# A change to a kernel

A Trainium2 kernel in raw Bass. Each change is traced through the code before it is run; then its result is given, and at the end why.

## The inputs

From the reference program:

~~~python
kernel_name = 'mk_gnn_ffn_d1_gnn_r8_6712c6'
~~~

The reference program's inputs, by name, type and shape:

~~~text
x: float32 [12500, 256]
src: int32 [200000]
dst: int32 [200000]
edge_weight: float32 [200000]
L0_gnn_W: float32 [256, 256]
L0_gnn_b: float32 [256]
L0_ffn_W_gat: float32 [256, 16]
L0_ffn_att_src: float32 [4, 4]
L0_ffn_att_dst: float32 [4, 4]
L0_ffn_b_gat: float32 [16]
L0_ffn_ln_gamma: float32 [16]
L0_ffn_ln_beta: float32 [16]
L0_ffn_W1: float32 [4, 256, 512]
L0_ffn_b1: float32 [4, 512]
L0_ffn_W2: float32 [4, 512, 256]
L0_ffn_b2: float32 [4, 256]
L0_ffn_edge_index: int32 [2, 131072]
~~~

## The kernel

This version passes the check below. Parts that the changes do not touch are left out, as marked.

~~~python
from contextlib import ExitStack
import concourse.bass as bass
from concourse import mybir
F32 = mybir.dt.float32
BF16 = mybir.dt.bfloat16
I32 = mybir.dt.int32
ALU = mybir.AluOpType
ACT = mybir.ActivationFunctionType
AX_X = mybir.AxisListType.X
ds = bass.ds
P = 128
NODES = 12500
FEAT = 256
TILES = -(-NODES // P)
# ... lines 15 to 17 left out
CH = 7
CHUNKS = TILES // CH
# ... lines 20 to 22 left out
GT = 4
GROUPS = -(-ETILES // GT)
# ... lines 25 to 27 left out
RING = 8
HALVES = FEAT // P
GEDGES = 131072
GCOLS = GEDGES // P
KEY_SHIFT = 14
KEY_TOP = 1 << 28
HCOLS = 32
HPIECES = GCOLS // HCOLS
HEADS, EXPERTS = 4, 4
HID = 2 * FEAT
HE = HEADS * EXPERTS
FB = HID // P
# ... lines 40 to 46 stand in the diff
SLOPE = 0.2
class Shared:
    pass
class Count:
    def __init__(self, eng, sem, start=0):
        self.eng, self.sem, self.n = eng, sem, start
    def inc(self, ins):
        self.n += 1
        return ins.then_inc(self.sem, 1)
    def done(self, ins):
        self.inc(ins)
        self.eng.wait_ge(self.sem, self.n)
def build(nc, x, src, dst, edge_weight, W, b, W_gat, att_src, att_dst, b_gat, gamma, beta,
# ... lines 60 to 66 left out
    m.row_dram = dram("row_dram", (NPAD, ROWF))
    m.adst_dram = dram("adst_dram", (NPAD, HEADS))
    m.adst_first = dram("adst_first", (GEDGES, HEADS))
    m.state_dram = dram("state_dram", (GEDGES, STATE))
    with ExitStack() as top:
        def sem(name):
            return top.enter_context(nc.semaphore(name))
# ... lines 74 to 78 left out
        m.eps = keep("eps", [P, 1])
# ... lines 80 to 84 left out
        m.last_pos = keep("last_pos", [P, TILES], I32)
        m.has_edges = keep("has_edges", [P, TILES])
        m.node_row = keep("node_row", [P, TILES, ROWF])
# ... lines 88 to 92 left out
            def sb(name, shape, dt=F32):
                return part1.enter_context(nc.sbuf_tensor(name, shape, dt))
# ... lines 95 to 105 left out
        m.w1 = keep("w1", [P, HALVES, EXPERTS, HID])
# ... lines 107 to 114 left out
def layernorm_and_plan(nc, sem, x, src, dst, ew, feats, m):
    with ExitStack() as ctx:
        def sb(name, shape, dt):
            return ctx.enter_context(nc.sbuf_tensor(name, shape, dt))
# ... lines 119 to 129 left out
        ge = sb("ge", [P, GROUPS], F32)
# ... lines 131 to 143 left out
        s_past = sem("a_past")
# ... lines 145 to 155 left out
        def _(sp):
# ... lines 157 to 164 left out
            def load(c, k):
                sp.dma_start(xin[:, k, :, :], x_tiles[:, ds(c * CH, CH), :]).then_inc(s_xin[k], 16)
            def store(c, k, n):
                sp.wait_ge(s_norm, n)
                sp.dma_start(f_tiles[:, ds(c * CH, CH), :], xout[:, k, :, :]).then_inc(s_out[k], 16)
# ... lines 170 to 175 left out
            for k in range(2):
# ... lines 177 to 180 left out
                else:
                    sp.dma_start(xin[:, k, 0:CH - 1, :], x_tiles[:, c * CH:FULL_TILES, :]).then_inc(s_xin[k], 16)
                    sp.wait_ge(s_clear, 1)
                    sp.dma_start(xin[0:LAST_ROWS, k, CH - 1, :], x[FULL_TILES * P:NODES, :]).then_inc(s_xin[k], 16)
            for k in range(2):
                store(CHUNKS - 2 + k, k, CHUNKS - 1 + k)
            for k in range(2):
                sp.wait_ge(s_out[k], 16 * (CHUNKS // 2))
        @block.gpsimd
        def _(pool):
# ... lines 191 to 197 left out
            pool.memset(m.eps[:], LN_EPS).then_inc(s_const, 1)
# ... lines 199 to 205 left out
            pool.affine_select(out=last_sel[:], in_=last_sel[:], compare_op=ALU.not_equal, fill=1.0,
                               base=1 - P, pattern=[[0, P]], channel_multiplier=1).then_inc(s_const, 1)
        @block.scalar
        def _(act):
            act.wait_ge(s_const, 1)
            with act.Fori(0, CHUNKS // 2) as i:
                for k in range(2):
                    act.wait_ge(s_var, i * 2 + (k + 1))
                    act.activation(rstd[:, k, :], mv[:, k, :, 1], ACT.Sqrt, bias=m.eps[:, 0:1]).then_inc(s_std, 1)
        @block.vector
        def _(v):
# ... lines 217 to 220 left out
            for n, t in enumerate((m.dst_t, m.src_t, m.ew_t)):
# ... lines 222 to 224 left out
                v.sem_inc(s_ev, 1)
# ... lines 226 to 244 left out
            v.sem_inc(s_ev, 1)
# ... lines 246 to 259 left out
            v.sem_inc(s_ev, 1)
            def normalise(i, k, last=False):
# ... lines 262 to 267 left out
                v.sem_inc(s_past, 1)
# ... lines 269 to 272 left out
                v.reciprocal(rstd[:, k, :], rstd[:, k, :]).then_inc(s_v, 1)
# ... lines 274 to 288 left out
            v.wait_ge(s_norm, CHUNKS - 2)
            v.memset(xin[:, 1, CH - 1, :], 0.0).then_inc(s_clear, 1)
            normalise(CHUNKS // 2 - 1, 1, last=True)
            v.wait_ge(s_norm, CHUNKS)
# ... lines 293 to 310 left out
def weighted_sums(nc, sem, feats, edge_index, x, W, b, W_gat, m):
    XS = 4
    with ExitStack() as ctx:
        def sb(name, shape, dt=F32):
            return ctx.enter_context(nc.sbuf_tensor(name, shape, dt))
        def pb(name, cols=512):
            return ctx.enter_context(nc.psum_tensor(name, [P, cols], F32))
        rows = sb("rows", [P, RING, GT, FEAT])
        idx = sb("idx", [P, 2, RING, GT], I32)
# ... lines 320 to 343 left out
        s_got = [sem(f"b_gathered{k}") for k in range(RING)]
        s_past = sem("b_past")
# ... lines 346 to 352 left out
        s_a = sem("b_scalar")
# ... lines 354 to 376 left out
        def _(sp):
# ... lines 378 to 382 left out
            with sp.Fori(1, full_rounds + 1) as i:
                for k in range(RING):
                    sp.wait_ge(s_got[k], i * (16 * GT))
                    sp.sem_inc(s_ready, 1)
            for k in range(left):
                sp.wait_ge(s_got[k], (full_rounds + 1) * 16 * GT)
                sp.sem_inc(s_ready, 1)
        @block.gpsimd
        def _(pool):
            def indices(i, half):
# ... lines 393 to 395 left out
                pool.sem_inc(s_past, 1)
            def gather(k, half):
                for j in range(GT):
                    pool.indirect_dma_start(rows[:, k, j, :], None, feats,
                                            bass.IndirectOffsetOnAxis(ap=idx[:, half, k, j:j + 1], axis=0)
                                            ).then_inc(s_got[k], 16)
            def refill(i, k, half):
                end = pool.value_load(m.group_end[0:1, ds(i * RING + (k - RING), 1)], min_val=1, max_val=STEPS)
                pool.wait_ge(s_mm, end)
                pool.sem_inc(s_past, 1)
# ... lines 406 to 417 left out
            c.inc(pool.affine_select(out=shift_dn[:], in_=shift_dn[:], compare_op=ALU.not_equal, fill=1.0,
                                     base=1, pattern=[[-1, P]], channel_multiplier=1))
# ... lines 420 to 433 left out
        def _(act):
# ... lines 435 to 440 left out
            def tile(j, r):
# ... lines 442 to 448 left out
                if not real or 2 <= j < TILES + 2:
                    n = j - 2
                    if not real or n >= 2:
                        act.wait_ge(s_x1o[par], j * 8 - (16 + 8 * par))
                        act.sem_inc(s_past, 1)
                    act.activation(x1[:, par, :], psX[:, 0:FEAT], ACT.Copy, accum_out=m.mean[:, ds(n, 1)]
                                   ).then_inc(s_a, 1)
                    act.wait_ge(s_a, j * 2 - 3)
                    act.sem_inc(s_past, 1)
                    act.mul(m.mean[:, ds(n, 1)], m.mean[:, ds(n, 1)], -1.0 / FEAT).then_inc(s_a, 1)
                    act.dma_start(m.x1_dram.rearrange("(t p) f -> t p f", p=P)[ds(n, 1), :, :].rearrange(
                        "t p f -> p (t f)"), x1[:, par, :]).then_inc(s_x1o[par], 16)
                    act.wait_ge(s_a, j * 2 - 2)
                    act.sem_inc(s_past, 1)
# ... lines 463 to 474 left out
            act.sem_inc(s_evac, 1)
# ... lines 476 to 550 left out
        def _(v):
            c = Count(v, s_s)
            def one_hots(s, r, first=False):
# ... lines 554 to 556 left out
                v.tensor_scalar(rel[:, r, :], m.dst_t[:, ds(g * GT, GT)], m.step_base[:, ds(s, 1)], None,
                                ALU.subtract).then_inc(s_rel, 1)
# ... lines 559 to 605 left out
            def sort_piece(n, buf):
# ... lines 607 to 617 left out
                if 9 <= n < PIECES - 1:
                    v.sem_inc(s_turn, 1)
                return buf
            def sort_end(buf):
# ... lines 622 to 629 left out
                v.sem_inc(s_turn, 1)
# ... lines 631 to 647 left out
def attention_terms(nc, sem, att_src, att_dst, m):
    with ExitStack() as ctx:
        def sb(name, shape, dt=F32):
            return ctx.enter_context(nc.sbuf_tensor(name, shape, dt))
# ... lines 652 to 672 left out
        def _(act):
            act.activation(std[:], m.rstd[:], ACT.Sqrt, bias=m.eps[:, 0:1], scale=1.0 / FEAT).then_inc(s_std, 1)
# ... lines 675 to 680 left out
        def _(v):
# ... lines 682 to 686 left out
            c.done(v.tensor_tensor(m.node_row[:, :, 0:HE], m.node_row[:, :, 0:HE],
                                   m.rstd[:, :, None].to_broadcast([P, TILES, HE]), ALU.mult))
            v.wait_ge(s_att, 32)
            for q, o in enumerate((m.node_row[:, :, HE:ROWF], m.node_dst[:])):
                c.done(v.tensor_tensor(prod[:, q, :, :], m.node_row[:, :, 0:HE],
                                       att[:, q:q + 1, :].to_broadcast([P, TILES, HE]), ALU.mult))
                c.done(v.tensor_reduce(o, prod[:, q, :, :].rearrange("p t (h e) -> p t h e", e=EXPERTS), AX_X,
                                       ALU.add))
                v.sem_inc(s_row, 1)
def late_experts(nc, sem, ctx, m, name, first, pairs):
    def sb(what, shape):
        return ctx.enter_context(nc.sbuf_tensor(f"{name}_{what}", shape, F32))
    def pb(what, shape):
        return ctx.enter_context(nc.psum_tensor(f"{name}_{what}", shape, F32))
    lane = Shared()
# ... lines 702 to 708 left out
    psY = pb("ps_y_turned", [P, HALVES, N2])
    s_x, s_yn, s_ty, s_yt = (sem(f"{name}_{w}") for w in ("x_loaded", "normed", "y_turned", "yt_ready"))
    s_l1 = sem(f"{name}_layer1")
    s_hid = sem(f"{name}_hidden_ready")
    s_l2 = sem(f"{name}_layer2")
# ... lines 714 to 720 stand in the diff
        def normalise(n):
            act.wait_ge(s_x, n * 16 + 16)
            act.sem_inc(s_past, 1)
            for t in range(2):
                q = act.activation(yn[:, t, :], xl[:, t, :], ACT.Identity,
                                   scale=m.rstd[:, ds((first + n) * 2 + t, 1)],
                                   bias=m.shift[:, ds((first + n) * 2 + t, 1)])
# ... lines 728 to 731 left out
        def hidden(e):
            n = u * EXPERTS + e
            for q in range(2):
# ... lines 735 to 737 left out
                for f in range(2):
                    t = act.activation(hid[:, e % 2, 2 * q + f, :], psL[(e % 2) * 2 + q][:, f, :], ACT.Gelu,
                                       bias=m.b1c[:, e, 2 * q + f:2 * q + f + 1])
                t.then_inc(s_hid, 1)
        def store(e):
# ... lines 743 to 747 left out
            act.dma_start(m.y_dram.rearrange("(t p) e f -> p t e f", p=P)[:, ds((first + u) * 2, 2), e, :],
                          yo[:, e % 2, :, :]).then_inc(s_st[e % 2], 16)
        if u is None:
            for s, start in ((s_hid, 4), (s_l2, 2), (s_yo, 2)):
                act.sem_inc(s, start)
            for s in s_st:
                act.sem_inc(s, 16)
# ... lines 755 to 757 left out
            return
        hidden(0)
        if more:
            load(u + 1)
        hidden(1)
# ... lines 763 to 775 stand in the diff
            for t in range(2):
                for h in range(HALVES):
                    q = pe.transpose(psY[:, h, t * P:(t + 1) * P], yn[:, t, h * P:(h + 1) * P], m.ident[:])
            q.then_inc(s_ty, 1)
        def layer1(e):
# ... lines 781 to 783 left out
            for q in range(2):
                pe.wait_ge(s_hid, n * 2 + (q + 1))
                for f in range(2):
                    for h in range(HALVES):
                        t = pe.matmul(psL[(e % 2) * 2 + q][:, f, :],
                                      m.w1[:, h, e, (2 * q + f) * P:(2 * q + f + 1) * P],
# ... lines 790 to 807 left out
        if more:
# ... lines 809 to 814 left out
    def scalar(act, start, stop):
        if start == 0:
            scalar_pair(act, None, True)
        if start < min(stop, pairs - 1):
            with act.Fori(start, min(stop, pairs - 1)) as u:
                scalar_pair(act, u, True)
        if stop == pairs:
            scalar_pair(act, pairs - 1, False)
    def tensor(pe, start, stop):
        if start == 0:
            tensor_pair(pe, None, True)
        if start < min(stop, pairs - 1):
            with pe.Fori(start, min(stop, pairs - 1)) as u:
                tensor_pair(pe, u, True)
        if stop == pairs:
            tensor_pair(pe, pairs - 1, False)
# ... lines 831 to 837 stand in the diff
        def sb(name, shape, dt):
            return ctx.enter_context(nc.sbuf_tensor(name, shape, dt))
        GB, SLOTS = 16, 4
        BATCHES = GCOLS // GB
        WEIGHT_LOADS = HALVES + FB + 2 * EXPERTS
        w1, w2, b1c, b2r = m.w1, m.w2, m.b1c, m.b2r
# ... lines 844 to 848 left out
        got = sb("got", [P, SLOTS, GB, STATE], F32)
        idx = sb("d_idx", [P, SLOTS, GB], I32)
        lo = sb("lo", [P, GCOLS], BF16)
        hi = sb("hi", [P, GCOLS], BF16)
        hot_lo = sb("hot_lo", [P, HCOLS, P], BF16)
        hot_hi = sb("hot_hi", [P, HCOLS, TILES], BF16)
        di = hot_lo[:].rearrange("p a b -> p (a b)").bitcast(I32)[:, 0:2 * GCOLS].rearrange("p (n j) -> p n j", n=2)
        iota_b = sb("iota_b", [P, P], BF16)
        zero_b = sb("zero_b", [P, P], BF16)
        before = sb("before", [P, P], F32)
# ... lines 859 to 861 left out
        sidx = sb("sidx", [P, 2, CH], I32)
        sdat = sb("sdat", [P, 2, CH, HEADS], F32)
# ... lines 864 to 873 left out
        s_got = [sem(f"d_gathered{k}") for k in range(SLOTS)]
        s_past = sem("d_past")
        s_mv = [sem(f"d_moved{k}") for k in range(SLOTS)]
        s_v, s_hh, s_hm = sem("d_count_vector"), sem("d_hot"), sem("d_hist")
# ... lines 878 to 881 left out
        def _(sp):
            sp.dma_start(di[:, 0, :], edge_index[1, :].rearrange("(p j) -> p j", p=P)).then_inc(s_ei, 16)
            for k in range(HALVES):
                sp.dma_start(w1[:, k, :, :], W1[:, k * P:(k + 1) * P, :].rearrange("e p n -> p e n")).then_inc(s_w, 16)
            for k in range(FB):
                sp.dma_start(w2[:, k, :, :], W2[:, k * P:(k + 1) * P, :].rearrange("e p n -> p e n")).then_inc(s_w, 16)
            for e in range(EXPERTS):
                sp.dma_start(b2r[:, e, :], b2[e:e + 1, :].to_broadcast([P, FEAT])).then_inc(s_w, 16)
# ... lines 890 to 892 left out
            def move(i, k):
                sp.wait_ge(s_got[k], i * (16 * GB) + 16 * GB)
                sp.dma_start(m.states[:, ds(i * (SLOTS * GB) + k * GB, GB), :], got[:, k, :, :]
                             ).then_inc(s_mv[k], 16)
# ... lines 897 to 899 left out
            for k in range(SLOTS):
                sp.wait_ge(s_mv[k], 16 * (BATCHES // SLOTS))
        @block.gpsimd
        def _(pool):
# ... lines 904 to 912 left out
            def batch(i, k, first=False):
                if not first:
                    pool.wait_ge(s_mv[k], i * 16)
                pool.tensor_copy(idx[:, k, :], m.src_sorted[:, ds(i * (SLOTS * GB) + k * GB, GB)]
                                 ).then_inc(s_pi, 1)
                pool.wait_ge(s_pi, i * SLOTS + (k + 1))
                pool.sem_inc(s_past, 1)
                for j in range(GB):
                    pool.indirect_dma_start(got[:, k, j, 0:ROWF], None, m.row_dram,
                                            bass.IndirectOffsetOnAxis(ap=idx[:, k, j:j + 1], axis=0)
                                            ).then_inc(s_got[k], 16)
# ... lines 924 to 929 left out
            def spread(i, k, first=False):
                if not first:
                    pool.wait_ge(s_sc[k], i * (16 * CH))
                pool.tensor_copy(sidx[:, k, :], m.first_pos[:, ds((i * 2 + k) * CH, CH)])
                pool.tensor_copy(sdat[:, k, :, :], m.node_dst[:, ds((i * 2 + k) * CH, CH), :]).then_inc(s_sd, 1)
                pool.wait_ge(s_sd, i * 2 + (k + 1))
                pool.sem_inc(s_past, 1)
# ... lines 937 to 945 left out
            for k in range(2):
                pool.wait_ge(s_sc[k], 16 * CH * (CHUNKS // 2))
        @block.scalar
        def _(act):
# ... lines 950 to 953 left out
            def hidden(n, e, first=False):
                for q in range(2):
# ... lines 956 to 958 left out
                    for f in range(2):
                        t = act.activation(hid[:, e % 2, 2 * q + f, :], psL[(e % 2) * 2 + q][:, f, :], ACT.Gelu,
                                           bias=b1c[:, e, 2 * q + f:2 * q + f + 1])
# ... lines 962 to 966 left out
            def pair(i, k, first=False, last=False):
                for e in range(EXPERTS):
                    hidden(i * EXPERTS + e, e, first=first and e < 2)
                    if e == 0 and not last:
                        load(i + 2, k)
                    if e >= 1:
                        store(i * EXPERTS + (e - 1), e - 1, i)
                    elif not first:
                        store(i * EXPERTS - 1, EXPERTS - 1, i - 1)
# ... lines 976 to 988 left out
        def _(pe):
# ... lines 990 to 1021 left out
            def pair(i, k, first=False):
                for e in range(EXPERTS):
                    if e == 2 and not (isinstance(i, int) and i == EARLY_PAIRS - 1):
                        turn(i + 1)
                    layer1(i, k, i * EXPERTS + e, e, first=first and e < 2)
                    if e >= 1:
                        layer2(i * EXPERTS + (e - 1), e - 1, first=first and e < 3)
                    elif not first:
                        layer2(i * EXPERTS - 1, EXPERTS - 1)
            def count(q):
                pe.wait_ge(s_hh, q + 1)
                for j in range(HCOLS):
                    t = pe.matmul(psC[:, 0:TILES], hot_lo[:, j, :], hot_hi[:, j, :], start=False, stop=False)
                t.then_inc(s_hm, 1)
            turn(0)
            pair(0, 0, first=True)
            with pe.Fori(0, HLOOP) as u:
                for k in range(2):
                    count(u * 2 + k)
                    pair(u * 2 + (k + 1), (k + 1) % 2)
# ... lines 1042 to 1045 left out
            with pe.Fori(HLOOP, (EARLY_PAIRS - 1) // 2 - 1) as u:
                for k in range(2):
                    pair(u * 2 + (k + 1), (k + 1) % 2)
            pair(EARLY_PAIRS - 2, 1)
            pair(EARLY_PAIRS - 1, 0)
            layer2(EARLY_PAIRS * EXPERTS - 1, EXPERTS - 1)
        @block.vector
        def _(v):
            c = Count(v, s_v)
            v.wait_ge(s_ei, 16)
            c.done(v.tensor_scalar(di[:, 1, :], di[:, 0, :], P - 1, None, ALU.bitwise_and))
            c.done(v.tensor_copy(lo[:], di[:, 1, :]))
            c.done(v.tensor_scalar(di[:, 1, :], di[:, 0, :], 7, None, ALU.arith_shift_right))
# ... lines 1059 to 1072 stand in the diff
                    v.wait_ge(s_st[e], i * 16)
                v.tensor_tensor(yo[:, e, :, :], psO[e % 2][:], b2r[:, e:e + 1, :].to_broadcast([P, 2, FEAT]),
                                ALU.add).then_inc(s_yo, 1)
            def normalise(i, k):
                v.wait_ge(s_x[k], (i // 2) * 16 + 16 if isinstance(i, int) else i * 8 + (16 - 8 * k))
                if not isinstance(i, int) or i >= 1:
                    v.wait_ge(s_ty, i)
                for t in range(2):
                    o = v.tensor_scalar(yn[:, t, :], xd[:, k, t, :], m.mean[:, ds(i * 2 + t, 1)],
                                        m.rstd[:, ds(i * 2 + t, 1)], ALU.subtract, ALU.mult)
                o.then_inc(s_yn, 1)
# ... lines 1084 to 1090 stand in the diff
                for e in range(EXPERTS):
                    if e == 3 and between:
                        between()
# ... lines 1094 to 1099 stand in the diff
                v.sem_inc(s_cnt, 1)
                v.wait_ge(s_hm, HPIECES + 2)
                c.done(v.tensor_copy(tot[:], psC[:, P:P + TILES]))
                c.done(v.tensor_tensor_scan(pos[:, 0, :], m.ones[:, 0:TILES], tot[:], 0.0, ALU.mult, ALU.add))
                c.done(v.tensor_tensor(pos[:, 0, :], pos[:, 0, :], tot[:], ALU.subtract))
                c.done(v.tensor_tensor(pos[:, 0, :], pos[:, 0, :], psC[:, 2 * P:2 * P + TILES], ALU.add))
                c.inc(v.tensor_scalar(m.has_edges[:], cnt[:], 0.5, None, ALU.is_gt))
                c.done(v.tensor_tensor(pos[:, 1, :], pos[:, 0, :], cnt[:], ALU.add))
                c.done(v.tensor_scalar(cnt[:], m.has_edges[:], -4.0 * GEDGES, 4.0 * GEDGES, ALU.mult, ALU.add))
                c.inc(v.tensor_tensor(m.first_pos[:], pos[:, 0, :], cnt[:], ALU.add))
                c.done(v.scalar_tensor_tensor(m.last_pos[:], pos[:, 1, :], -1.0, cnt[:], ALU.add, ALU.add))
# ... lines 1111 to 1124 stand in the diff
                    pair(u * 2 + (k + 1), 1 - k)
            pair(EARLY_PAIRS - 2, 1)
            pair(EARLY_PAIRS - 1, 0)
def segment_softmax(nc, sem, m):
    with ExitStack() as ctx:
        def sb(name, shape, dt=F32):
            return ctx.enter_context(nc.sbuf_tensor(name, shape, dt))
# ... lines 1132 to 1136 left out
        tail = sb("tail", [P, 2, ROWF])
        tail_t = sb("tail_t", [ROWF, 2, P])
        carried = sb("carried", [ROWF, P + 1])
        cin = sb("cin", [P, 2, ROWF])
# ... lines 1141 to 1143 left out
        lane = late_experts(nc, sem, ctx, m, "scan", EARLY_PAIRS, SCAN_PAIRS)
        s_ad, s_af = sem("e_adst"), sem("e_adst_first")
        s_v, s_t, s_a, s_ask, s_go = sem("e_vector"), sem("e_turned"), sem("e_scalar"), sem("e_ask_pe"), sem("e_ask_act")
# ... lines 1147 to 1149 left out
        mx = states[:, :, ROWF:STATE]
# ... lines 1151 to 1163 left out
        def _(act):
            lane.scalar(act, 0, 2)
            act.wait_ge(s_go, 1)
            act.activation(decay[:], decay[:], ACT.Exp).then_inc(s_a, 1)
            act.activation(by_head(states[:, :, HE:ROWF]), e[:], ACT.Exp).then_inc(s_a, 1)
            act.wait_ge(s_go, 2)
            act.activation(tail[:, 1, 0:HEADS], tail[:, 1, 0:HEADS], ACT.Exp).then_inc(s_a, 1)
            lane.scalar(act, 2, SCAN_PAIRS)
            lane.wait_stored(act, SCAN_PAIRS)
        @block.tensor
        def _(pe):
            lane.tensor(pe, 0, 1)
            for n, w in enumerate((HEADS, ROWF)):
                pe.wait_ge(s_ask, 2 * n + 1)
                for k in range(2):
                    t = pe.transpose(psT[0:w, k * P:(k + 1) * P], tail[:, k, 0:w], m.ident[:])
                t.then_inc(s_t, 1)
# ... lines 1181 to 1188 stand in the diff
            def carry(n, w, start, op0, op1):
                v.sem_inc(s_ask, 1)
                v.wait_ge(s_t, 2 * n + 1)
                c.done(v.tensor_copy(tail_t[0:w, :, :], psT[0:w, 0:2 * P].rearrange("p (k n) -> p k n", k=2)))
                c.inc(v.memset(carried[0:w, 0:1], start))
                c.done(v.tensor_tensor_scan(carried[0:w, 1:P + 1], tail_t[0:w, 1, :], tail_t[0:w, 0, :], start,
                                            op0, op1))
                v.sem_inc(s_ask, 1)
# ... lines 1197 to 1203 left out
            for h in range(HEADS):
                c.inc(v.tensor_tensor_scan(adst[:, :, h], m.seg_keep[:], adst[:, :, h], 0.0, ALU.mult, ALU.add))
            c.inc(v.tensor_scalar(limit, m.seg_keep[:], 2 * BIG, -BIG, ALU.mult, ALU.add))
            v.wait_ge(s_v, c.n)
            c.done(v.tensor_tensor(e[:], by_head(states[:, :, HE:ROWF]), by_head(adst), ALU.add))
# ... lines 1209 to 1229 left out
            v.sem_inc(s_go, 1)
            v.sem_inc(s_go, 1)
            v.wait_ge(s_a, 1)
            c.inc(v.tensor_tensor(decay[:], decay[:], m.seg_keep[:, None, :].to_broadcast([P, HEADS, GCOLS]),
                                  ALU.mult))
            v.wait_ge(s_a, 2)
# ... lines 1236 to 1238 left out
            head = [ch // EXPERTS if ch < HE else ch - HE for ch in range(ROWF)]
            for q in range(ROWF // HEADS):
                for k in range(HEADS):
                    ch = q * HEADS + k
                    c.inc(v.tensor_tensor_scan(e[:, k, :], decay[:, head[ch], :], states[:, :, ch], 0.0,
                                               ALU.mult, ALU.add))
                v.wait_ge(s_v, c.n)
                c.done(v.tensor_copy(tail[:, 0, q * HEADS:(q + 1) * HEADS], e[:, :, GCOLS - 1]))
            v.wait_ge(s_a, 3)
            c.done(v.tensor_scalar(cin[:, 1, 0:HEADS], tail[:, 1, 0:HEADS], whole[:, 0:1], None, ALU.mult))
            c.inc(v.tensor_copy(tail[:, 1, 0:HE].rearrange("p (h x) -> p h x", x=EXPERTS),
                                cin[:, 1, 0:HEADS][:, :, None].to_broadcast([P, HEADS, EXPERTS])))
            c.done(v.tensor_copy(tail[:, 1, HE:ROWF], cin[:, 1, 0:HEADS]))
            carry(1, ROWF, 0.0, ALU.mult, ALU.add)
            for ch in range(ROWF):
                c.inc(v.tensor_tensor_scan(states[:, :, ch], decay[:, head[ch], :], states[:, :, ch],
                                           cin[:, 1, ch:ch + 1], ALU.mult, ALU.add))
            v.wait_ge(s_v, c.n)
            v.sem_inc(s_fin, 1)
def combine(nc, sem, b_gat, gamma, beta, out, m):
    with ExitStack() as ctx:
        def sb(name, shape, dt=F32):
            return ctx.enter_context(nc.sbuf_tensor(name, shape, dt))
        T = TILES
# ... lines 1263 to 1270 stand in the diff
        top_ = sb("top_", [P, T, HEADS])
        w1 = sb("f_w1", [P, T, HEADS])
        w0 = sb("f_w0", [P, T, HEADS])
        den = sb("den", [P, T, HEADS])
        num = sb("num", [P, T, HE])
        tmp = sb("f_tmp", [P, T, HE])
        vec = sb("vec", [P, 3, HE])
        one = sb("one", [P, 4, T])
        sc = sb("sc", [P, T, EXPERTS])
        rank = sb("rank", [P, T, EXPERTS])
        ge = sb("f_ge", [P, T, EXPERTS])
        ys = sb("ys", [P, SLOTS, 2, EXPERTS, FEAT])
        xs = sb("xs", [P, SLOTS, 2, FEAT])
        LATE = EARLY_PAIRS + SCAN_PAIRS
# ... lines 1285 to 1293 stand in the diff
        s_g, s_sum, s_done = sem("f_gates"), sem("f_summing"), sem("f_pair_done")
        y_t = m.y_dram.rearrange("(t p) e f -> p t e f", p=P)
        x1_t = m.x1_dram.rearrange("(t p) f -> p t f", p=P)
        out_t = out[0:FULL_TILES * P, :].rearrange("(t p) f -> p t f", p=P)
        block = ctx.enter_context(nc.Block())
        @block.sync
        def _(sp):
            for n, a in enumerate((b_gat, gamma, beta)):
                sp.dma_start(vec[:, n, :], a.rearrange("(o c) -> o c", o=1).to_broadcast([P, HE])).then_inc(s_c, 16)
            def load(i, k):
                sp.dma_start(ys[:, k, :, :, :], y_t[:, ds(i * (2 * SLOTS) + 2 * k, 2), :, :]).then_inc(s_in[k], 16)
                sp.dma_start(xs[:, k, :, :], x1_t[:, ds(i * (2 * SLOTS) + 2 * k, 2), :]).then_inc(s_in[k], 16)
            for k in range(SLOTS):
                load(0, k)
            with sp.Fori(1, ROUNDS - 1) as i:
                for k in range(SLOTS):
                    sp.wait_ge(s_out[k], i * 16)
                    load(i, k)
            for k in range(SLOTS):
                sp.wait_ge(s_out[k], (ROUNDS - 1) * 16)
                late = PAIRS - SLOTS + k - LATE
                if late >= 0:
                    lane.wait_stored(sp, late + 1)
                load(ROUNDS - 1, k)
        @block.gpsimd
# ... lines 1319 to 1347 stand in the diff
            with pool.Fori(0, ROUNDS - 1) as i:
                for k in range(SLOTS):
                    store(i, k)
            for k in range(SLOTS - 1):
                store(ROUNDS - 1, k)
            k = SLOTS - 1
            pool.wait_ge(s_done, PAIRS)
            pool.dma_start(out_t[:, T - 2, :], xs[:, k, 0, :]).then_inc(s_out[k], 16)
            pool.dma_start(out[FULL_TILES * P:NODES, :], xs[0:LAST_ROWS, k, 1, :]).then_inc(s_out[k], 16)
            for k in range(SLOTS):
# ... lines 1358 to 1440 stand in the diff
                        q = v.scalar_tensor_tensor(xs[:, k, t, :], ys[:, k, t, e, :],
                                                   sc[:, ds(i * (2 * SLOTS) + (2 * k + t), 1), e],
                                                   xs[:, k, t, :], ALU.mult, ALU.add)
                    if e < EXPERTS - 1:
# ... lines 1445 to 1453 stand in the diff
def kernel(**inputs):
    import numpy as _np
    import concourse.bacc as _bacc
    from concourse import mybir as _mybir
    from concourse.bass_utils import run_bass_kernel_spmd as _run
# ... lines 1459 to 1468 left out
~~~

## The check

Each version is built for the chip and then run in the instruction-level simulator with its race detector on. The run must end, and the outputs must be finite and agree with the reference within bounds. A version can fail by a data race, a semaphore race, a deadlock, NaN or inf, wrong values, a read of memory that it has not written, or a refusal by the build. The simulator fills memory that was never written with NaN and refuses most reads of bytes that still belong to an earlier tile. The race detector takes semaphore waits and drains, with what follows from them, as order. Queue order serves between TensorE's matmuls and transposes, except in the row-tile case below; on another engine it does not order a compute instruction's write after an earlier compute instruction's read, whatever the distance. It also counts as data races, when nothing orders them, two engines on one PSUM bank and 32-partition quadrant, reads included; two matmuls from different row tiles of one tiling mode into one bank and quadrant; and two Pool instructions in which different Q7 cores both read or both write the same 16 partitions, the cores being counted from each operand's start partition. A wait on an engine's compute instruction covers its earlier compute instructions. Most reads of SBUF or PSUM bytes last written under another tensor's name are refused, padding included.

## Change 1, to the kernel above

~~~diff
--- before.py
+++ after.py
@@ -40,7 +40,7 @@
 PAIRS = TILES // 2
 N2 = 2 * P
 EARLY_PAIRS = 39
-SCAN_PAIRS = 5
+SCAN_PAIRS = 4
 ROWF = HE + HEADS
 STATE = HE + 2 * HEADS
 BIG = 1.5e38
@@ -714,7 +714,7 @@
     s_yo = sem(f"{name}_out_ready")
     s_st = [sem(f"{name}_stored{k}") for k in range(2)]
     s_past = sem(f"{name}_past")
-    def scalar_pair(act, u, more):
+    def scalar_pair(act, u, more, between=()):
         def load(n):
             act.dma_start(xl[:], m.x1_dram.rearrange("(t p) f -> p t f", p=P)[:, ds((first + n) * 2, 2), :]
                           ).then_inc(s_x, 16)
@@ -763,13 +763,19 @@
         if more:
             normalise(u + 1)
         store(0)
+        if between:
+            between[0]()
         hidden(2)
         store(1)
         if more:
             out_of_psum(u + 1)
+        if between:
+            between[1]()
         hidden(3)
         store(2)
         store(3)
+        if between:
+            between[2]()
     def tensor_pair(pe, u, more):
         def turn(n):
             pe.wait_ge(s_yn, n + 1)
@@ -831,7 +837,7 @@
     def wait_stored(eng, n):
         for s in s_st:
             eng.wait_ge(s, 32 * n + 16)
-    lane.scalar, lane.tensor, lane.wait_stored = scalar, tensor, wait_stored
+    lane.scalar, lane.scalar_pair, lane.tensor, lane.wait_stored = scalar, scalar_pair, tensor, wait_stored
     return lane
 def gather_and_experts(nc, sem, W1, b1, W2, b2, edge_index, m):
     with ExitStack() as ctx:
@@ -1059,14 +1065,15 @@
             c.done(v.tensor_copy(hi[:], di[:, 1, :]))
             v.wait_ge(s_pc, 5)
             v.wait_ge(s_w, 16 * WEIGHT_LOADS)
-            def hots(q, first=False):
-                if not first:
+            def hots(q, n):
+                part, wide, t = ((lo, P, hot_lo), (hi, TILES, hot_hi))[n]
+                if n == 0 and not (isinstance(q, int) and q == 0):
                     v.wait_ge(s_hm, q)
-                for part, wide, t in ((lo, P, hot_lo), (hi, TILES, hot_hi)):
-                    o = v.tensor_tensor(t[:], iota_b[:, None, 0:wide].to_broadcast([P, HCOLS, wide]),
-                                        part[:, ds(q * HCOLS, HCOLS)][:, :, None].to_broadcast([P, HCOLS, wide]),
-                                        ALU.is_equal)
-                o.then_inc(s_hh, 1)
+                o = v.tensor_tensor(t[:], iota_b[:, None, 0:wide].to_broadcast([P, HCOLS, wide]),
+                                    part[:, ds(q * HCOLS, HCOLS)][:, :, None].to_broadcast([P, HCOLS, wide]),
+                                    ALU.is_equal)
+                if n == 1:
+                    o.then_inc(s_hh, 1)
             def outs(n, e, i, first=False):
                 v.wait_ge(s_l2, n + 1)
                 if not first:
@@ -1084,7 +1091,7 @@
             def out_of_psum(i, k):
                 v.wait_ge(s_ty, i + 1)
                 v.tensor_copy(yt[:, k, :, :], psY[:]).then_inc(s_yt, 1)
-            def pair(i, k, first=False, between=None):
+            def pair(i, k, first=False, between=None, count=False):
                 more = not (isinstance(i, int) and i == EARLY_PAIRS - 1)
                 if more:
                     normalise(i + 1, 1 - k)
@@ -1094,6 +1101,8 @@
                     outs(i * EXPERTS + e, e, i, first=first)
                     if e == 1 and more:
                         out_of_psum(i + 1, 1 - k)
+                    if count and e < 2:
+                        hots(i, e)
             def positions():
                 v.wait_ge(s_hm, HPIECES + 1)
                 c.done(v.tensor_copy(cnt[:], psC[:, 0:TILES]))
@@ -1111,14 +1120,11 @@
                 v.sem_inc(s_pos, 1)
             normalise(0, 0)
             out_of_psum(0, 0)
-            hots(0, first=True)
-            pair(0, 0, first=True)
+            pair(0, 0, first=True, count=True)
             with v.Fori(0, HLOOP - 1) as u:
                 for k in range(2):
-                    hots(u * 2 + (k + 1))
-                    pair(u * 2 + (k + 1), 1 - k)
-            hots(HPIECES - 1)
-            pair(HPIECES - 1, 1)
+                    pair(u * 2 + (k + 1), 1 - k, count=True)
+            pair(HPIECES - 1, 1, count=True)
             pair(HPIECES, 0, between=positions)
             with v.Fori(HLOOP, (EARLY_PAIRS - 1) // 2 - 1) as u:
                 for k in range(2):
@@ -1181,8 +1187,8 @@
                 pe.wait_ge(s_ask, 2 * n + 2)
                 pe.transpose(psB[:, 0:w], carried[0:w, 0:P], m.ident[0:w, 0:w]).then_inc(s_t, 1)
                 if n == 0:
-                    lane.tensor(pe, 1, 4)
-            lane.tensor(pe, 4, SCAN_PAIRS)
+                    lane.tensor(pe, 1, SCAN_PAIRS - 1)
+            lane.tensor(pe, SCAN_PAIRS - 1, SCAN_PAIRS)
         @block.vector
         def _(v):
             c = Count(v, s_v)
@@ -1263,8 +1269,10 @@
         SLOTS = 7
         ROUNDS = PAIRS // SLOTS
         assert PAIRS % SLOTS == 0
-        got = sb("f_got", [P, 2, CH, STATE])
-        idx = sb("f_idx", [P, 2, CH], I32)
+        PART = [0, 3 * 2 * SLOTS, T]
+        GOT = 4
+        got = sb("f_got", [P, GOT, CH, STATE])
+        idx = sb("f_idx", [P, GOT, CH], I32)
         ns = sb("ns", [P, T, STATE])
         mxm = sb("mxm", [P, T, HEADS])
         e0 = sb("e0", [P, T, HEADS])
@@ -1285,9 +1293,9 @@
         lane = late_experts(nc, sem, ctx, m, "last", LATE, PAIRS - LATE)
         assert LATE >= PAIRS - SLOTS
         s_c, s_i = sem("f_const"), sem("f_idx_ready")
-        s_got = [sem("f_gathered0"), sem("f_gathered1")]
+        s_got = [sem(f"f_gathered{k}") for k in range(GOT)]
         s_past = sem("f_past")
-        s_ns, s_mv = sem("f_states_ready"), sem("f_moved")
+        s_mv = sem("f_moved")
         s_v, s_go, s_a = sem("f_vector"), sem("f_ask_act"), sem("f_act")
         s_in = [sem(f"f_loaded{k}") for k in range(SLOTS)]
         s_out = [sem(f"f_stored{k}") for k in range(SLOTS)]
@@ -1319,29 +1327,24 @@
         def _(pool):
             pool.memset(got[:], 0.0).then_inc(s_i, 1)
             pool.wait_ge(s_i, 1)
-            def fetch(i, k):
-                pool.tensor_copy(idx[:, k, :], m.last_pos[:, ds((i * 2 + k) * CH, CH)]).then_inc(s_i, 1)
-                pool.wait_ge(s_i, i * 2 + (k + 2))
+            def fetch(c, k):
+                pool.tensor_copy(idx[:, k, :], m.last_pos[:, ds(c * CH, CH)]).then_inc(s_i, 1)
+                pool.wait_ge(s_i, c + 2)
                 pool.sem_inc(s_past, 1)
                 for j in range(CH):
                     pool.indirect_dma_start(got[:, k, j, :], None, m.state_dram,
                                             bass.IndirectOffsetOnAxis(ap=idx[:, k, j:j + 1], axis=0),
                                             bounds_check=GEDGES - 1, oob_is_err=False).then_inc(s_got[k], 16)
-            def move(i, k):
-                pool.wait_ge(s_got[k], i * (16 * CH) + 16 * CH)
-                pool.tensor_copy(ns[:, ds((i * 2 + k) * CH, CH), :], got[:, k, :, :]).then_inc(s_mv, 1)
-                pool.wait_ge(s_mv, i * 2 + (k + 1))
-                pool.sem_inc(s_past, 1)
-            fetch(0, 0)
-            with pool.Fori(0, CHUNKS // 2 - 1) as i:
-                fetch(i, 1)
-                move(i, 0)
-                fetch(i + 1, 0)
-                move(i, 1)
-            fetch(CHUNKS // 2 - 1, 1)
-            move(CHUNKS // 2 - 1, 0)
-            move(CHUNKS // 2 - 1, 1)
-            pool.sem_inc(s_ns, 1)
+            def move(c, k):
+                pool.wait_ge(s_got[k], (c // GOT + 1) * (16 * CH))
+                pool.tensor_copy(ns[:, c * CH:(c + 1) * CH, :], got[:, k, :, :]).then_inc(s_mv, 1)
+            for c in range(CHUNKS + 2):
+                if c < CHUNKS:
+                    if c >= GOT:
+                        pool.wait_ge(s_mv, c - GOT + 1)
+                    fetch(c, c % GOT)
+                if c >= 2:
+                    move(c - 2, (c - 2) % GOT)
             def store(i, k):
                 pool.wait_ge(s_done, i * SLOTS + (k + 1))
                 pool.dma_start(out_t[:, ds(i * (2 * SLOTS) + 2 * k, 2), :], xs[:, k, :, :]).then_inc(s_out[k], 16)
@@ -1358,83 +1361,96 @@
                 pool.wait_ge(s_out[k], 16 * (ROUNDS + (k == SLOTS - 1)))
         @block.scalar
         def _(act):
-            lane.scalar(act, 0, 3)
-            act.wait_ge(s_go, 1)
-            act.activation(w1[:], w1[:], ACT.Exp).then_inc(s_a, 1)
-            act.activation(w0[:], w0[:], ACT.Exp).then_inc(s_a, 1)
-            act.wait_ge(s_go, 2)
-            act.activation(one[:, 1, :], one[:, 1, :], ACT.Sqrt, bias=m.eps[:, 0:1]).then_inc(s_a, 1)
-            act.wait_ge(s_go, 3)
-            act.activation(ge[:], ge[:], ACT.Exp).then_inc(s_a, 1)
-            lane.scalar(act, 3, PAIRS - LATE)
-            lane.wait_stored(act, PAIRS - LATE)
+            def weights(n):
+                a, b = PART[n], PART[n + 1]
+                act.wait_ge(s_go, 3 * n + 1)
+                act.activation(w1[:, a:b, :], w1[:, a:b, :], ACT.Exp).then_inc(s_a, 1)
+                act.activation(w0[:, a:b, :], w0[:, a:b, :], ACT.Exp).then_inc(s_a, 1)
+            def deviation(n):
+                a, b = PART[n], PART[n + 1]
+                act.wait_ge(s_go, 3 * n + 2)
+                act.activation(one[:, 1, a:b], one[:, 1, a:b], ACT.Sqrt, bias=m.eps[:, 0:1]).then_inc(s_a, 1)
+            def gate(n):
+                a, b = PART[n], PART[n + 1]
+                act.wait_ge(s_go, 3 * n + 3)
+                act.activation(ge[:, a:b, :], ge[:, a:b, :], ACT.Exp).then_inc(s_a, 1)
+            between = [[lambda f=f, n=n: f(n) for f in (weights, deviation, gate)] for n in range(2)]
+            first, second, pairs = 1, 3, PAIRS - LATE
+            lane.scalar(act, 0, first)
+            lane.scalar_pair(act, first, True, between[0])
+            lane.scalar(act, first + 1, second)
+            lane.scalar_pair(act, second, True, between[1])
+            lane.scalar(act, second + 1, pairs)
+            lane.wait_stored(act, pairs)
         @block.tensor
         def _(pe):
             lane.tensor(pe, 0, PAIRS - LATE)
         @block.vector
         def _(v):
             c = Count(v, s_v)
-            heads4 = lambda a: a[:, :, :, None].to_broadcast([P, T, HEADS, EXPERTS])
             wide = lambda a: a.rearrange("p t (h x) -> p t h x", x=EXPERTS)
-            per16 = lambda a: a[:, :, None].to_broadcast([P, T, HE])
-            row = lambda n: vec[:, n:n + 1, :].to_broadcast([P, T, HE])
-            has4 = m.has_edges[:, :, None].to_broadcast([P, T, HEADS])
             c.done(v.tensor_tensor(e0[:], m.node_row[:, :, HE:ROWF], m.node_dst[:], ALU.add))
             c.done(v.scalar_tensor_tensor(e0[:], e0[:], SLOPE, e0[:], ALU.mult, ALU.max))
             c.done(v.tensor_scalar(one[:, 0, :], m.has_edges[:], BIG, -BIG, ALU.mult, ALU.add))
-            v.wait_ge(s_ns, 1)
-            c.done(v.tensor_tensor(mxm[:], ns[:, :, ROWF:STATE], has4, ALU.mult))
-            c.done(v.tensor_tensor(mxm[:], mxm[:], one[:, 0, :][:, :, None].to_broadcast([P, T, HEADS]), ALU.add))
-            c.done(v.tensor_tensor(top_[:], mxm[:], e0[:], ALU.max))
-            c.inc(v.tensor_tensor(w1[:], mxm[:], top_[:], ALU.subtract))
-            c.done(v.tensor_tensor(w0[:], e0[:], top_[:], ALU.subtract))
-            v.sem_inc(s_go, 1)
-            v.wait_ge(s_a, 2)
-            c.done(v.tensor_tensor(w1[:], w1[:], has4, ALU.mult))
-            c.inc(v.tensor_tensor(wide(num[:]), wide(ns[:, :, 0:HE]), heads4(w1[:]), ALU.mult))
-            c.inc(v.tensor_tensor(wide(tmp[:]), wide(m.node_row[:, :, 0:HE]), heads4(w0[:]), ALU.mult))
-            c.done(v.tensor_tensor(den[:], ns[:, :, HE:ROWF], w1[:], ALU.mult))
-            c.inc(v.tensor_tensor(num[:], num[:], tmp[:], ALU.add))
-            c.done(v.tensor_tensor(den[:], den[:], w0[:], ALU.add))
-            c.done(v.tensor_scalar(den[:], den[:], 1e-16, None, ALU.add))
-            c.done(v.reciprocal(den[:], den[:]))
-            c.done(v.tensor_tensor(wide(num[:]), wide(num[:]), heads4(den[:]), ALU.mult))
-            v.wait_ge(s_c, 48)
-            c.done(v.tensor_tensor(num[:], num[:], row(0), ALU.add))
-            c.done(v.tensor_reduce(one[:, 0, :], num[:], AX_X, ALU.add))
-            c.done(v.tensor_scalar(one[:, 0, :], one[:, 0, :], 1.0 / HE, None, ALU.mult))
-            c.done(v.tensor_tensor(num[:], num[:], per16(one[:, 0, :]), ALU.subtract))
-            c.done(v.tensor_tensor(tmp[:], num[:], num[:], ALU.mult))
-            c.done(v.tensor_reduce(one[:, 1, :], tmp[:], AX_X, ALU.add))
-            c.done(v.tensor_scalar(one[:, 1, :], one[:, 1, :], 1.0 / HE, None, ALU.mult))
-            v.sem_inc(s_go, 1)
-            v.wait_ge(s_a, 3)
-            c.done(v.reciprocal(one[:, 1, :], one[:, 1, :]))
-            c.done(v.tensor_tensor(num[:], num[:], per16(one[:, 1, :]), ALU.mult))
-            c.done(v.tensor_tensor(num[:], num[:], row(1), ALU.mult))
-            c.done(v.tensor_tensor(num[:], num[:], row(2), ALU.add))
-            c.done(v.tensor_reduce(sc[:], num[:].rearrange("p t (h x) -> p t x h", x=EXPERTS), AX_X, ALU.add))
-            c.done(v.tensor_scalar(sc[:], sc[:], 1.0 / HEADS, None, ALU.mult))
-            c.done(v.memset(rank[:], 0.0))
-            for a in range(EXPERTS - 1):
-                n = EXPERTS - 1 - a
-                c.done(v.tensor_tensor(ge[:, :, 0:n], sc[:, :, a:a + 1].to_broadcast([P, T, n]), sc[:, :, a + 1:EXPERTS],
-                                       ALU.is_ge))
-                c.inc(v.tensor_reduce(one[:, 2, :], ge[:, :, 0:n], AX_X, ALU.add))
-                c.done(v.tensor_tensor(rank[:, :, a + 1:EXPERTS], rank[:, :, a + 1:EXPERTS], ge[:, :, 0:n], ALU.add))
-                c.done(v.tensor_scalar(one[:, 2, :], one[:, 2, :], -1.0, float(n), ALU.mult, ALU.add))
-                c.done(v.tensor_tensor(rank[:, :, a], rank[:, :, a], one[:, 2, :], ALU.add))
-            c.done(v.tensor_scalar(rank[:], rank[:], 1.5, None, ALU.is_lt))
-            c.done(v.tensor_reduce(one[:, 3, :], sc[:], AX_X, ALU.max))
-            c.done(v.tensor_tensor(ge[:], sc[:], one[:, 3, :][:, :, None].to_broadcast([P, T, EXPERTS]), ALU.subtract))
-            v.sem_inc(s_go, 1)
-            v.wait_ge(s_a, 4)
-            c.done(v.tensor_tensor(ge[:], ge[:], rank[:], ALU.mult))
-            c.done(v.tensor_reduce(one[:, 3, :], ge[:], AX_X, ALU.add))
-            c.done(v.reciprocal(one[:, 3, :], one[:, 3, :]))
-            c.done(v.tensor_tensor(sc[:], ge[:], one[:, 3, :][:, :, None].to_broadcast([P, T, EXPERTS]), ALU.mult))
-            base = c.n
-            def pair(i, k):
+            def gates(part):
+                a, b = PART[part], PART[part + 1]
+                n4 = [P, b - a, HEADS]
+                heads4 = lambda q: q[:, :, :, None].to_broadcast(n4 + [EXPERTS])
+                per16 = lambda q: q[:, :, None].to_broadcast([P, b - a, HE])
+                row = lambda n: vec[:, n:n + 1, :].to_broadcast([P, b - a, HE])
+                has4 = m.has_edges[:, a:b, None].to_broadcast(n4)
+                v.wait_ge(s_mv, b // CH)
+                c.done(v.tensor_tensor(mxm[:, a:b, :], ns[:, a:b, ROWF:STATE], has4, ALU.mult))
+                c.done(v.tensor_tensor(mxm[:, a:b, :], mxm[:, a:b, :], one[:, 0, a:b][:, :, None].to_broadcast([P, b - a, HEADS]), ALU.add))
+                c.done(v.tensor_tensor(top_[:, a:b, :], mxm[:, a:b, :], e0[:, a:b, :], ALU.max))
+                c.inc(v.tensor_tensor(w1[:, a:b, :], mxm[:, a:b, :], top_[:, a:b, :], ALU.subtract))
+                c.done(v.tensor_tensor(w0[:, a:b, :], e0[:, a:b, :], top_[:, a:b, :], ALU.subtract))
+                v.sem_inc(s_go, 1)
+                v.wait_ge(s_a, 4 * part + 2)
+                c.done(v.tensor_tensor(w1[:, a:b, :], w1[:, a:b, :], has4, ALU.mult))
+                c.inc(v.tensor_tensor(wide(num[:, a:b, :]), wide(ns[:, a:b, 0:HE]), heads4(w1[:, a:b, :]), ALU.mult))
+                c.inc(v.tensor_tensor(wide(tmp[:, a:b, :]), wide(m.node_row[:, a:b, 0:HE]), heads4(w0[:, a:b, :]), ALU.mult))
+                c.done(v.tensor_tensor(den[:, a:b, :], ns[:, a:b, HE:ROWF], w1[:, a:b, :], ALU.mult))
+                c.inc(v.tensor_tensor(num[:, a:b, :], num[:, a:b, :], tmp[:, a:b, :], ALU.add))
+                c.done(v.tensor_tensor(den[:, a:b, :], den[:, a:b, :], w0[:, a:b, :], ALU.add))
+                c.done(v.tensor_scalar(den[:, a:b, :], den[:, a:b, :], 1e-16, None, ALU.add))
+                c.done(v.reciprocal(den[:, a:b, :], den[:, a:b, :]))
+                c.done(v.tensor_tensor(wide(num[:, a:b, :]), wide(num[:, a:b, :]), heads4(den[:, a:b, :]), ALU.mult))
+                v.wait_ge(s_c, 48)
+                c.done(v.tensor_tensor(num[:, a:b, :], num[:, a:b, :], row(0), ALU.add))
+                c.done(v.tensor_reduce(one[:, 0, a:b], num[:, a:b, :], AX_X, ALU.add))
+                c.done(v.tensor_scalar(one[:, 0, a:b], one[:, 0, a:b], 1.0 / HE, None, ALU.mult))
+                c.done(v.tensor_tensor(num[:, a:b, :], num[:, a:b, :], per16(one[:, 0, a:b]), ALU.subtract))
+                c.done(v.tensor_tensor(tmp[:, a:b, :], num[:, a:b, :], num[:, a:b, :], ALU.mult))
+                c.done(v.tensor_reduce(one[:, 1, a:b], tmp[:, a:b, :], AX_X, ALU.add))
+                c.done(v.tensor_scalar(one[:, 1, a:b], one[:, 1, a:b], 1.0 / HE, None, ALU.mult))
+                v.sem_inc(s_go, 1)
+                v.wait_ge(s_a, 4 * part + 3)
+                c.done(v.reciprocal(one[:, 1, a:b], one[:, 1, a:b]))
+                c.done(v.tensor_tensor(num[:, a:b, :], num[:, a:b, :], per16(one[:, 1, a:b]), ALU.mult))
+                c.done(v.tensor_tensor(num[:, a:b, :], num[:, a:b, :], row(1), ALU.mult))
+                c.done(v.tensor_tensor(num[:, a:b, :], num[:, a:b, :], row(2), ALU.add))
+                c.done(v.tensor_reduce(sc[:, a:b, :], num[:, a:b, :].rearrange("p t (h x) -> p t x h", x=EXPERTS), AX_X, ALU.add))
+                c.done(v.tensor_scalar(sc[:, a:b, :], sc[:, a:b, :], 1.0 / HEADS, None, ALU.mult))
+                c.done(v.memset(rank[:, a:b, :], 0.0))
+                for x in range(EXPERTS - 1):
+                    n = EXPERTS - 1 - x
+                    c.done(v.tensor_tensor(ge[:, a:b, 0:n], sc[:, a:b, x:x + 1].to_broadcast([P, b - a, n]), sc[:, a:b, x + 1:EXPERTS],
+                                           ALU.is_ge))
+                    c.inc(v.tensor_reduce(one[:, 2, a:b], ge[:, a:b, 0:n], AX_X, ALU.add))
+                    c.done(v.tensor_tensor(rank[:, a:b, x + 1:EXPERTS], rank[:, a:b, x + 1:EXPERTS], ge[:, a:b, 0:n], ALU.add))
+                    c.done(v.tensor_scalar(one[:, 2, a:b], one[:, 2, a:b], -1.0, float(n), ALU.mult, ALU.add))
+                    c.done(v.tensor_tensor(rank[:, a:b, x], rank[:, a:b, x], one[:, 2, a:b], ALU.add))
+                c.done(v.tensor_scalar(rank[:, a:b, :], rank[:, a:b, :], 1.5, None, ALU.is_lt))
+                c.done(v.tensor_reduce(one[:, 3, a:b], sc[:, a:b, :], AX_X, ALU.max))
+                c.done(v.tensor_tensor(ge[:, a:b, :], sc[:, a:b, :], one[:, 3, a:b][:, :, None].to_broadcast([P, b - a, EXPERTS]), ALU.subtract))
+                v.sem_inc(s_go, 1)
+                v.wait_ge(s_a, 4 * part + 4)
+                c.done(v.tensor_tensor(ge[:, a:b, :], ge[:, a:b, :], rank[:, a:b, :], ALU.mult))
+                c.done(v.tensor_reduce(one[:, 3, a:b], ge[:, a:b, :], AX_X, ALU.add))
+                c.done(v.reciprocal(one[:, 3, a:b], one[:, 3, a:b]))
+                c.done(v.tensor_tensor(sc[:, a:b, :], ge[:, a:b, :], one[:, 3, a:b][:, :, None].to_broadcast([P, b - a, EXPERTS]), ALU.mult))
+            def pair(i, k, base):
                 v.wait_ge(s_in[k], i * 32 + 32)
                 for e in range(EXPERTS):
                     for t in range(2):
@@ -1445,9 +1461,14 @@
                         q.then_inc(s_v, 1)
                         v.wait_ge(s_v, (i * SLOTS + k) * (EXPERTS - 1) + (base + e + 1))
                 q.then_inc(s_done, 1)
-            with v.Fori(0, ROUNDS) as i:
-                for k in range(SLOTS):
-                    pair(i, k)
+            for part in range(2):
+                gates(part)
+                first, stop = PART[part] // (2 * SLOTS), PART[part + 1] // (2 * SLOTS)
+                base = c.n
+                c.n += (stop - first) * SLOTS * (EXPERTS - 1)
+                with v.Fori(first, stop) as i:
+                    for k in range(SLOTS):
+                        pair(i, k, base - first * SLOTS * (EXPERTS - 1))
 _INS = ["x", "src", "dst", "edge_weight", "L0_gnn_W", "L0_gnn_b", "L0_ffn_W_gat", "L0_ffn_att_src",
         "L0_ffn_att_dst", "L0_ffn_b_gat", "L0_ffn_ln_gamma", "L0_ffn_ln_beta", "L0_ffn_W1", "L0_ffn_b1",
         "L0_ffn_W2", "L0_ffn_b2", "L0_ffn_edge_index"]
~~~

### Trace

1. The hunks in order.
 - Constants: `SCAN_PAIRS` 5 to 4.
 - `late_experts`: `scalar_pair` gains `between`, called after `store(0)`, after `out_of_psum(u + 1)` and after `store(3)`; it is exported on `lane`.
 - `gather_and_experts`, vector: `hots(q, n)` builds `hot_lo` (n=0) or `hot_hi` (n=1). `pair(..., count=True)` issues them after `outs` for e=0 and e=1. Semaphores `s_hm`, `s_hh`.
 - `segment_softmax`, tensor: lane ranges become (1, 3) and (3, 4).
 - `combine`: `PART=[0,42,98]`, four slots of `got`, `idx` and `s_got`; `s_ns` goes.
 - Pool: fetch and move unrolled over 14 chunks.
 - Scalar: the activations run in halves inside lane pairs 1 and 3.
 - Vector: `gates(part)` on tiles a:b, then a loop of pairs with a shifted `base`.

2. Pair coverage. TILES=98, PAIRS=49, and LATE=39+4=43, so the last lane has 6 pairs. `assert LATE >= PAIRS - SLOTS` is 43 >= 42. Does the last load round still wait for the right stores? `late = PAIRS - SLOTS + k - LATE` = k-1. At k=0, pair 42 belongs to the scan lane, whose ACT runs `lane.wait_stored(act, SCAN_PAIRS)` in the earlier phase. At k=1..6 the waits are for 1..6 late pairs, s_st >= 48..208: 16 at the start plus 32 per pair. Rounds 0..5 read pairs 0..41, all below 43. Closed.

3. Scan lane with 4 pairs. ACT: `lane.scalar(act, 0, 2)` is the prologue plus pairs 0 and 1; `lane.scalar(act, 2, 4)` is Fori(2,3) plus pair 3 with more=False. PE: (0,1) is prologue and pair 0; (1,3) is Fori(1,3); (3,4) finds 3 < min(4,3) false and emits pair 3. Each pair appears once. Can PE block ACT? PE reaches the second carry's `s_ask` waits after pair 2. That pair needs ACT pair 2, which sits behind `s_go` 1 and 2. The vector gives both back to back after the first carry, before waiting on `s_a`. The second carry's request is needed by PE only after pair 2. No cycle.

4. Histogram counts. HPIECES=1024/32=32. Vector pair 0 issues hots(0), the Fori issues 1..30 and pair 31 issues 31: 32 pieces. The `HLOOP` definition is left out. The old loop, `Fori(0, HLOOP - 1)` plus piece HPIECES-1, fixes it at 16, and PE's Fori(0,16) counts 0..31.

5. Does moving hots inside the pair deadlock? PE runs pair(i), then count(i), then pair(i+1). count(i) does `pe.wait_ge(s_hh, q + 1)`. The increment comes from hots(i,1), after vector `outs` e=1. That `outs` needs layer2(1), issued in PE pair(i) at e=2, before count(i). `out_of_psum(i + 1)`, just before hots(i,1), needs `turn(i + 1)`, also at PE e=2; its `s_yn` comes from normalise at the head of vector pair(i). Layer2(3) of pair i comes after count(i), but in vector pair(i) only `outs` e=3 needs it, later than hots(i,1). The wait of hots(i,0), s_hm >= i, is for count(i-1), which PE issued before pair(i).
 - i=0: no s_hm wait; s_hh becomes 1, then count(0).
 - i=15: s_hm >= 15, s_hh becomes 16.
 - i=31: s_hm >= 31, s_hh becomes 32, count(31), PE pair(32). `positions` runs at e=3 of vector pair 32, as before.
 No cycle.

6. Is a one-hot buffer overwritten while PE reads it, or read too early? hots(i,0) waits for count(i-1), whose last matmul carries `s_hm`; hots(i,1) follows that same wait, so `hot_hi` is safe as well. The increment sits only on n=1; the check takes a wait on an engine's compute instruction as covering its earlier compute instructions, so `hot_lo` is visible to PE. `di` aliases `hot_lo`, but its last read is `c.done(v.tensor_copy(hi[:], di[:, 1, :]))`, waited before the first hots. Both bear one tensor name, and both are 8192 bytes.

7. Pool fetch and move. s_i: memset gives 1, fetch(c) gives c+2, and `pool.wait_ge(s_i, c + 2)` agrees at c=0 (2), 6 (8) and 13 (15). Order: fetch0, fetch1, fetch2, move0, fetch3, move1, then wait s_mv >= 1, fetch4 into slot 0, move2. Is `got[0]` still being read? s_mv >= 1 means move0 completed. At c=13 the wait is s_mv >= 10, so moves 0..9 are done, and slot 1 was last read by move9. The `idx` slot is free because move(c-4) waited for all seven gathers. The former `s_past` after a move is gone, but fetch's copy stands behind the s_mv wait, and the gathers stand behind its `s_i` wait.

8. `s_got` values: move(c) waits (c//4+1)*112. For c=0, 112; c=6 on slot 2, 224; c=13 on slot 1, 448. The slot's next seven gathers are issued only after that move, so no later DMA can fill the count. Out-of-bounds rows leave zeros or old finite rows, since all four slots are memset first; `has4` multiplies them by zero.

9. Are the `ns` rows ready? `v.wait_ge(s_mv, b // CH)` is 6 for tiles 0..41 and 14 for 42..97. Pool writes of later chunks touch other tiles. Every move feeding a part is covered, which replaces `s_ns`.

10. ACT ranges in the last lane: scalar(0,1) is prologue and pair 0; `scalar_pair` 1; scalar(2,3) is pair 2; `scalar_pair` 3; scalar(4,6) is Fori(4,5) and pair 5 with more=False. All six once, matching `lane.tensor(pe, 0, 6)`. The lambdas bind `f=f, n=n`, so late binding does not bite. Each part adds 3 to s_go and 4 to s_a: waits are s_go 1,2,3 then 4,5,6, and s_a 2,3,4 then 6,7,8.

11. Can ACT in pair 3 wait for ever on s_go 4? The vector must first do rounds 0..2 (pairs 0..20). Their loads need only `s_out`, stored by Pool after its moves. None needs the last lane. Waits on `wait_stored` begin only in the last round, after gates(1). While ACT stalls, PE stalls as well, but gates uses no PE. No cycle.

12. The vector's s_v in pairs. Part 0: base=c.n, first=0; each pair adds 3, and 3*7*3=63 is added to c.n. Part 1: the base passed is c.n-63, so i=3, k=0, e=0 waits 63+(c.n-63)+1 = c.n+1. The middle trip i=5, k=3 gives 38*3=114, minus 63 is 51, being 17 pairs done. The last, i=6, k=6: 144-63=81, 27 pairs done. Exact, and gates(1) starts with the right c.n.

13. Do the halves share bytes? `e0` and `one[:, 0, :]` are made whole beforehand, and gates(0) overwrites only `one[:, 0, 0:42]`, so part 1's mask survives. `sc`, `rank`, `ge`, `w1`, `w0`, `num`, `tmp` and `den` are all sliced a:b; pairs of rounds 0..2 read `sc` tiles 0..41. Within gates the inc/done chain is the old one. `x` replaces `a` as the rank index, so the slice bound `a` is not shadowed. Broadcast shapes use b-a = 42 or 56 throughout, with at most three free dims.

14. Space: `got` grows by 1344 bytes and `idx` by 56 per partition, small; the total cannot be formed from the printed lines. Semaphores grow by one net.

15. No fault was found. The riskiest new access is PE's read of `hot_lo`/`hot_hi` in count(i), now fed from inside the pair; `o.then_inc(s_hh, 1)` at n=1 with the `s_hm` wait at n=0 closes it both ways. Next is the reuse of `got` slots, closed by `pool.wait_ge(s_mv, c - GOT + 1)`. The residual risk lies in the left-out lines and the unseen space total. The forecast is a pass.

Verdict before the run: it passes the check (chance of passing: 88 in 100).

### Result

The version passed the check.

## Why change 1 passed

A near version failed with a data race:

~~~text
PsumBankConflict: PSUM bank conflict (core 0): PE WRITE(scan_ps_expert0) and the earlier Activation READ(scan_ps_expert0) both use PSUM bank 5, partitions 0-31, and nothing orders them: the earlier instruction is Activation instruction #1935 and engine PE is only synchronized with Activation instructions through #1934.
Prior Instruction I-22788 : ACT TensorCopy wait:S[scan_stored0]>=128 out=[dt.float32@scan_expert_out_set:[[1024, 128], [1, 512]]] in=[dt.float32@scan_ps_expert0_set:[[512, 128], [1, 512]]]  update:S[scan_out_ready]++1
[cut]
~~~

From that version to this one:

~~~diff
--- before.py
+++ after.py
@@ -1188,6 +1188,6 @@
                 pe.transpose(psB[:, 0:w], carried[0:w, 0:P], m.ident[0:w, 0:w]).then_inc(s_t, 1)
                 if n == 0:
-                    lane.tensor(pe, 1, 4)
-            lane.tensor(pe, 4, SCAN_PAIRS)
+                    lane.tensor(pe, 1, SCAN_PAIRS - 1)
+            lane.tensor(pe, SCAN_PAIRS - 1, SCAN_PAIRS)
         @block.vector
         def _(v):
~~~

The change lowers `SCAN_PAIRS` to 4, so the PE calls that cut the scan lane into ranges must move with it. `tensor` ends with `if stop == pairs: tensor_pair(pe, pairs - 1, False)`, tested on `stop` alone. In the near version `lane.tensor(pe, 1, 4)` already runs pairs 1, 2 and 3. `lane.tensor(pe, 4, SCAN_PAIRS)` is then (4, 4): its `Fori` is skipped, but `stop == pairs` holds and pair 3 is issued again. Its waits ask for counts that the first pair 3 already used, so they cannot hold back a repeat.

The message shows PE writing `scan_ps_expert0` with Activation's read of it unordered. That read waits for `scan_stored0` >= 128, which is 16 + 3*32 + 16: likely the e=2 output copy of pair 3. The writer is likely a layer-2 matmul of the repeated pair; its body is left out.

`lane.tensor(pe, 1, SCAN_PAIRS - 1)` is (1, 3), pairs 1 and 2, and (3, 4) issues pair 3 once, matching ACT's (0, 2) and (2, 4). With 5 pairs the old literals were right, since 4 was `SCAN_PAIRS - 1`. The deciding rule is in the code; that two engines on one PSUM bank and quadrant conflict is in the message and in the Trainium skill's PSUM page, which gives a hardware error.

The trace in hindsight. The forecast was right. Step 3 decided it: it expanded PE's ranges as (0,1), (1,3) and (3,4), found pair 3 emitted once and checked ACT's ranges too. It did not note that an empty range ending at `pairs` still emits a pair, which is what broke the near version, and step 15 ranked other accesses as riskier. Step 3's "after the first carry" rests on left-out lines, as the call of that carry is not printed. The pass settles, for the build and the simulator, the space total left open in step 14 and the doubt about left-out lines in step 15.

To carry over. When a count that splits a pipelined lane changes, expand every range call on every engine that shares the lane, empty ranges included, and check that each index, the last one above all, is issued exactly once.
